# A change to a kernel

A Trainium2 kernel in raw Bass. Each change is traced through the code before it is run; then its result is given, and at the end why.

## The inputs

The reference program's inputs, by name, type and shape:

~~~text
L0_attn_x: float32 [1, 2048, 512]
L0_attn_w_qkv: float32 [1536, 512]
L0_attn_b_qkv: float32 [1536]
L0_attn_w_out: float32 [512, 512]
L0_attn_b_out: float32 [512]
L0_ffn_gate_W_packed: int32 [4096, 256]
L0_ffn_gate_scales: float32 [4096, 16]
L0_ffn_up_W_packed: int32 [4096, 256]
L0_ffn_up_scales: float32 [4096, 16]
L0_ffn_down_W_packed: int32 [512, 2048]
L0_ffn_down_scales: float32 [512, 128]
~~~

## The kernel

This version passes the check below. Parts that the changes do not touch are left out, as marked.

~~~python
from contextlib import ExitStack
import concourse.bass as bass
from concourse import mybir
ALU = mybir.AluOpType
ACT = mybir.ActivationFunctionType
AX = mybir.AxisListType
F32 = mybir.dt.float32
F32R = mybir.dt.float32r
F16 = mybir.dt.float16
BF16 = mybir.dt.bfloat16
I32 = mybir.dt.int32
P = 128
TOKENS = 2048
D = 512
KT = D // P
TB = 512
NTB = TOKENS // TB
# ... lines 18 to 25 left out
HEADS = 16
HD = D // HEADS
TT = TOKENS // P
VCOLS = HD + 1
LANE = 64
SM_SCALE = 1.0 / float(HD) ** 0.5
# ... lines 32 to 36 left out
MASKED = -1e30
def f32(ap):
    return ap.bitcast(F32)
def cols(i, n):
    return slice(i * n, (i + 1) * n)
def split_products(pe, out, w_high, w_low, x_high, x_low, first, last):
    pe.matmul(out, w_high, x_high, start=first, stop=False, skip_group_check=True)
    pe.matmul(out, w_high, x_low, start=False, stop=False, skip_group_check=True)
    return pe.matmul(out, w_low, x_high, start=False, stop=last, skip_group_check=True)
class Norm:
    def __init__(self, nc, ctx, tag, x, x_high, x_low, centred, squares, pairs, std, averager, eps,
                 mean_bank, var_bank, x_loaded):
        def sem(name):
            return ctx.enter_context(nc.semaphore(f"{tag}_{name}"))
# ... lines 51 to 67 left out
    def sum_pairs(self, engine, tb):
# ... lines 69 to 72 left out
        engine.tensor_tensor(self.pairs, self.x[:, 0:2, cols(tb, TB)], self.x[:, 2:4, cols(tb, TB)],
                             ALU.add).then_inc(self.pairs_ready, 1)
    def mean(self, pe, tb):
# ... lines 76 to 80 left out
        for k in range(2):
            last = pe.matmul(self.mean_bank[tb % 2], self.averager[:], self.pairs[:, k, :],
                             start=(k == 0), stop=(k == 1))
        last.then_inc(self.mean_ready, 1)
    def centre(self, dve, tb):
# ... lines 86 to 88 left out
        dve.tensor_tensor(self.centred[tb % 2], self.x[:, :, cols(tb, TB)],
# ... lines 90 to 102 left out
    def variance(self, pe, tb):
# ... lines 104 to 106 left out
        for k in range(2):
            last = pe.matmul(self.var_bank[tb % 2], self.averager[:], self.squares[:, k, :],
                             start=(k == 0), stop=(k == 1))
        last.then_inc(self.variance_ready, 1)
# ... lines 111 to 115 left out
    def scale(self, dve, tb):
# ... lines 117 to 122 left out
    def high(self, act, tb):
        for k in range(KT):
            act.wait_ge(self.normed_ready, KT * tb + k + 1)
            act.activation(self.x_high[:, k, cols(tb, TB)], self.centred[tb % 2][:, k, :], ACT.Copy)\
               .then_inc(self.high_ready, 1)
    def low(self, pool, tb):
        for k in range(KT):
            pool.wait_ge(self.high_ready, KT * tb + k + 1)
            pool.tensor_tensor(self.x_low[:, k, cols(tb, TB)], self.centred[tb % 2][:, k, :],
                               f32(self.x_high[:, k, cols(tb, TB)]), ALU.subtract).then_inc(self.low_ready, 1)
def ffn(nc, tag, x, bank, packed, scales, x_in, x_out):
    with ExitStack() as ctx:
        def sb(name, shape, dtype):
            return ctx.enter_context(nc.sbuf_tensor(f"{tag}_{name}", shape, dtype))
        def sem(name):
            return ctx.enter_context(nc.semaphore(f"{tag}_{name}"))
# ... lines 139 to 144 left out
        with ExitStack() as overlaid:
            def norm_sb(name, shape):
                return overlaid.enter_context(nc.sbuf_tensor(f"{tag}_{name}", shape, F32))
# ... lines 148 to 165 left out
        x_loaded = [sem(f"x_loaded{tb}") for tb in range(NTB)] if x_in is not None else None
        n = Norm(nc, ctx, tag, x, x_high, x_low, [centred0[:, :, :], centred1[:, :, :]],
# ... lines 168 to 185 left out
        block = ctx.enter_context(nc.Block())
        @block.sync
        def _(sp):
# ... lines 189 to 193 left out
            if x_in is not None:
                sp.dma_start(x[:, :, cols(0, TB)], x_in[:, :, cols(0, TB)]).then_inc(x_loaded[0], 16)
            for piece in range(NPIECE):
                load_words(0, piece)
            if x_in is not None:
                for tb in range(1, NTB):
                    sp.dma_start(x[:, :, cols(tb, TB)], x_in[:, :, cols(tb, TB)]).then_inc(x_loaded[tb], 16)
# ... lines 201 to 204 left out
            if x_out is not None:
                for tb in range(NTB):
                    for k in range(KT):
                        st = NTB * (NGROUP - 1) + tb
                        sp.wait_ge(down_free, KT * st + KT + k + 1)
                        sp.dma_start(x_out[:, k, cols(tb, TB)], x[:, k, cols(tb, TB)]).then_inc(stored, 16)
                sp.wait_ge(stored, 16 * NTB * KT)
        @block.tensor
        def _(pe):
            def gate_up_tile(gg, s, tb, m, first=False, norm=False):
                if not first:
                    pe.wait_ge(product_ready, 16 * gg + (8 * s + 2 * tb + m - 1))
                for out, piece in ((gate_bank[m], GATE), (up_bank[m], UP)):
                    if m == 0 and tb == 0:
                        pe.wait_ge(w_low_ready, 6 * gg + (3 * s + piece + 1))
                    for k in range(KT):
                        if norm and m == 0 and piece == GATE:
                            pe.wait_ge(n.low_ready, KT * tb + k + 1)
                        c, b = divmod(k, 2)
                        w = slice(c * GROUP + m * P, c * GROUP + (m + 1) * P)
                        last = split_products(
                            pe, out, w_high[s][:, b, piece, w], w_low[s][:, b, piece, w],
                            x_high[:, k, cols(tb, TB)], x_low[:, k, cols(tb, TB)],
                            k == 0, k == KT - 1)
                last.then_inc(gate_up_ready, 1)
# ... lines 230 to 232 left out
            def down(gg, s, tb):
# ... lines 234 to 236 left out
                for k in range(KT):
                    pe.wait_ge(down_free, 32 * gg + (16 * s + 4 * tb + k + 1))
                    for m in range(2):
                        last = split_products(
                            pe, down_bank[k], w_high[s][:, m, DOWN, cols(k, P)],
                            w_low[s][:, m, DOWN, cols(k, P)],
                            inner[:, tb % 2, m, 0, :], inner[:, tb % 2, m, 1, :], m == 0, m == 1)
                    last.then_inc(down_ready, 1)
            def group(gg, s, last_group):
                for tb in range(NTB):
                    if tb < NTB - 1:
                        gate_up(gg, s, tb + 1)
                    elif not last_group:
# ... lines 250 to 256 left out
            gate_up_tile(0, 0, 0, 0, first=True, norm=True)
            n.mean(pe, 3)
            gate_up_tile(0, 0, 0, 1, first=True)
# ... lines 260 to 278 left out
        def _(dve):
            def unpack(gg, s, piece, first=False):
# ... lines 281 to 296 left out
                if not first:
# ... lines 298 to 302 left out
            def gelu_tiles(gg, s, tb, tiles=range(2), first=False):
                for m in tiles:
# ... lines 305 to 314 left out
                    if not first:
# ... lines 316 to 318 left out
            def add_down(gg, s, tb):
                for k in range(KT):
                    dve.wait_ge(down_ready, 32 * gg + (16 * s + 4 * tb + k + 1))
                    dve.scalar_tensor_tensor(out=x[:, k, cols(tb, TB)], in0=down_bank[k],
                                             scalar=FFN_BACK, in1=x[:, k, cols(tb, TB)],
                                             op0=ALU.mult, op1=ALU.add).then_inc(down_free, 1)
            def group(gg, s, last_group):
                for tb in range(NTB):
                    if tb < NTB - 1:
                        gelu_tiles(gg, s, tb + 1)
                    elif not last_group:
# ... lines 330 to 336 left out
            unpack(0, 0, GATE, first=True)
            n.centre(dve, 0)
            unpack(0, 0, UP, first=True)
            n.sum_square_pairs(dve, 0)
            n.centre(dve, 1)
            n.scale(dve, 0)
            n.sum_square_pairs(dve, 1)
            unpack(0, 0, DOWN)
            n.scale(dve, 1)
            n.centre(dve, 2)
            n.sum_square_pairs(dve, 2)
            gelu_tiles(0, 0, 0, first=True)
            n.centre(dve, 3)
            n.scale(dve, 2)
# ... lines 351 to 353 left out
            dve.wait_ge(n.std_ready, NTB)
            dve.memset(signal[:], 0.0).then_inc(down_free, KT)
            n.scale(dve, 3)
# ... lines 357 to 373 left out
        def _(act):
# ... lines 375 to 379 left out
            def gelu_tiles(gg, s, tb, tiles=range(2), after_down=None):
                for m in tiles:
                    i = 8 * s + 2 * tb + m
                    act.wait_ge(gate_up_ready, 16 * gg + (i + 1))
                    act.activation(square[m], gate_bank[m], ACT.Square, scale=CODE).then_inc(square_ready, 1)
                    act.wait_ge(cubic_ready, 16 * gg + (i + 1))
                    act.activation(square[m], cubic[m], ACT.Tanh, scale=GELU_C * GELU_A * CODE)\
# ... lines 387 to 391 left out
            def group(gg, s, last_group):
                for tb in range(NTB):
                    if tb < NTB - 1:
                        gelu_tiles(gg, s, tb + 1)
                    elif not last_group:
# ... lines 397 to 418 left out
            act.wait_ge(n.low_ready, KT * NTB)
# ... lines 420 to 431 left out
        def _(pool):
# ... lines 433 to 443 left out
            def group(gg, s, last_group):
                for tb in range(NTB):
                    if tb < NTB - 1:
                        gelu_tiles(gg, s, tb + 1)
                    elif not last_group:
# ... lines 449 to 458 left out
            gelu_tiles(0, 0, 0)
            weight_low(0, 0, DOWN)
            n.low(pool, 2)
            gelu_tiles(0, 0, 1)
            n.low(pool, 3)
            gelu_tiles(0, 0, 2)
            weight_low(0, 1, GATE)
            weight_low(0, 1, UP)
            gelu_tiles(0, 0, 3)
            weight_low(0, 1, DOWN)
            gelu_tiles(0, 1, 0)
            group(0, 1, False)
            with pool.Fori(1, NGROUP // 2 - 1) as gg:
                group(gg, 0, False)
                group(gg, 1, False)
            group(NGROUP // 2 - 1, 0, False)
            group(NGROUP // 2 - 1, 1, True)
def tiles_of_block(b):
    diagonal = [4 * b + 3 - j for j in range(4)]
    if b < 2:
        return list(range(4 * b + 4))
    spread = [kt for j in range(4) for kt in (2 * j, 2 * j + 1, diagonal[j])]
    return spread + list(range(8, 4 * b))
LANES = [[(b, kt) for b in lane for kt in tiles_of_block(b)] for lane in ((3, 0), (2, 1))]
TILES = [tile for pair in zip(*LANES) for tile in pair]
BLOCKS = (3, 2, 1, 0)
RANK = {b: BLOCKS.index(b) for b in BLOCKS}
CHUNKS = [(b, qt, c) for b in BLOCKS for qt in range(4 * b, 4 * b + 4) for c in range(b + 1)]
SLOTS = len(TILES)
FIRST_OF_BLOCK = [[tile[0] for tile in TILES].index(b) for b in BLOCKS]
LAST_OF_BLOCK = [max(t for t in range(SLOTS) if TILES[t][0] == b) for b in BLOCKS]
LAST_CHUNK = {b: max(m for m in range(SLOTS) if CHUNKS[m][0] == b) for b in BLOCKS}
BANKS = [(3, 2), (0, 1)]
# ... lines 492 to 511 stand in the diff
    LOAD = 7 * 16
    def __init__(self, nc, ctx, max_bank, qk_parts, v_parts):
        def sb(name, shape, dtype):
            return ctx.enter_context(nc.sbuf_tensor(name, shape, dtype))
        def sem(name):
            return ctx.enter_context(nc.semaphore(name))
        self.queries, self.keys, self.values = [], [], []
        with ExitStack() as overlaid:
            self.norm_centred = overlaid.enter_context(nc.sbuf_tensor("qkv_centred", [P, 2, KT, TB], F32))
            self.norm_pairs = overlaid.enter_context(nc.sbuf_tensor("qkv_pairs", [P, 2, TB], F32))
        self.add_slot(nc, ctx)
        self.max_bank, self.qk_parts, self.v_parts = max_bank, qk_parts, v_parts
        self.chunk_max = sb("chunk_max", [P, 2, 4, NTB], F32)
        self.minus_max = sb("minus_max", [P, 2, 4], F32)
        self.max_parts = sb("max_parts", [P, 2, 4, 2], F32R)
        self.ident = sb("ident", [P, P], F32)
        self.ident_r = sb("ident_r", [P, P], F32R)
        self.ident_b = sb("ident_b", [P, P], BF16)
        self.key_mask = sb("key_mask", [P, P], F32)
        self.query_mask = sb("query_mask", [P, TB], F32)
        self.masked = sb("masked", [P, 2, TB], F32)
        self.token = sb("token", [P, len(DIAGONAL)], F32)
        self.key_mask_b = sb("key_mask_b", [P, P], BF16)
        with ExitStack() as overlaid:
            self.wv = overlaid.enter_context(nc.sbuf_tensor("wv", [P, KT, D], F32))
            self.wv_high = overlaid.enter_context(nc.sbuf_tensor("wv_high", [P, KT, D], F32R))
            self.wv_low = overlaid.enter_context(nc.sbuf_tensor("wv_low", [P, KT, D], F32R))
        self.add_slot(nc, ctx)
        self.filled = sem("filled")
        self.constants_ready = sem("heads_constants_ready")
        self.loaded = [sem(f"head_loaded{i}") for i in range(3)]
        self.max_scores_ready = sem("max_scores_ready")
        self.max_taken = sem("max_taken")
        self.max_steps = sem("max_steps")
        self.max_parts_ready = sem("max_parts_ready")
        self.rows_in_bank = sem("rows_in_bank")
        self.rows_ready = sem("rows_ready")
    def add_slot(self, nc, ctx):
        i = len(self.queries)
        self.queries.append(ctx.enter_context(nc.sbuf_tensor(f"queries{i}", [self.ROWS, TOKENS], F32R)))
        self.keys.append(ctx.enter_context(nc.sbuf_tensor(f"keys{i}", [self.ROWS, TOKENS], F32R)))
        self.values.append(ctx.enter_context(nc.sbuf_tensor(f"values{i}", [P, TT, VCOLS], F32)))
        ctx.enter_context(nc.sbuf_tensor(f"values_pad{i}", [P, TT, HD], F32))
    def fill_ones(self, engine, i):
        engine.memset(f32(self.keys[i][self.STACK:self.ROWS, :]), 1.0).then_inc(self.constants_ready, 1)
        engine.memset(self.values[i][:, :, HD:VCOLS], 1.0).then_inc(self.constants_ready, 1)
    def load(self, sp, h, i):
        for part, row in ((0, 0), (1, HD), (0, 2 * HD)):
            sp.dma_start(f32(self.queries[i][row:row + HD, :]),
                         self.qk_parts[part, bass.ds(h * HD, HD), :]).then_inc(self.loaded[i], 16)
        for part, row in ((0, 0), (0, HD), (1, 2 * HD)):
            sp.dma_start(f32(self.keys[i][row:row + HD, :]),
                         self.qk_parts[part, bass.ds(h * HD + D, HD), :]).then_inc(self.loaded[i], 16)
# ... lines 565 to 574 stand in the diff
            pe.wait_ge(self.rows_ready, 12 * hp + (NTB * s + RANK[j] + 1))
    def max_chunk(self, pe, hp, s, m):
        b, qt, c = CHUNKS[m]
        i = s % 3
        if m == 0:
            pe.wait_ge(self.loaded[i], self.LOAD * hp + self.LOAD * (s // 3 + 1))
        self.wait_for_max_bank(pe, hp, s, ("chunk", m))
        width = TB if c < b else (qt % 4 + 1) * P
        out = self.max_bank[max_bank_of(s, ("chunk", m))]
        last = pe.matmul(out[:, 0:width], self.queries[i][0:self.STACK, cols(qt, P)],
                         self.keys[i][0:self.STACK, c * TB:c * TB + width], start=True, stop=True,
                         skip_group_check=True)
        last.then_inc(self.max_scores_ready, 1)
    def rows(self, pe, hp, s, b):
        pe.wait_ge(self.max_parts_ready, 12 * hp + (4 * s + RANK[b] + 1))
        self.wait_for_max_bank(pe, hp, s, ("rows", b))
        for j in range(4):
            last = pe.matmul(self.max_bank[max_bank_of(s, ("rows", b))][0:2, cols(j, P)],
                             self.max_parts[:, b % 2, j, :], self.ident_r[:],
                             start=True, stop=True, skip_group_check=True)
        last.then_inc(self.rows_in_bank, 1)
    def take_max(self, dve, hp, s, m):
        b, qt, c = CHUNKS[m]
        dve.wait_ge(self.max_scores_ready, 120 * hp + (SLOTS * s + m + 1))
        width = TB if c < b else (qt % 4 + 1) * P
        scores = self.max_bank[max_bank_of(s, ("chunk", m))][:, 0:width]
        chunk_max = self.chunk_max[:, b % 2, qt % 4, c:c + 1]
        if c < b:
            dve.tensor_reduce(chunk_max, scores, AX.X, ALU.max).then_inc(self.max_taken, 1)
        else:
            d = DIAGONAL.index(m)
            if d >= 2:
                dve.wait_ge(self.max_taken, 120 * hp + (SLOTS * s + DIAGONAL[d - 2] + 1))
            elif s >= 1:
                dve.wait_ge(self.max_taken, 120 * hp + (SLOTS * (s - 1) + DIAGONAL[d - 2] + 1))
            dve.memset(self.token[:, d:d + 1], 0.0)
            dve.tensor_tensor_reduce(out=self.masked[:, d % 2, 0:width], in0=scores, in1=self.query_mask[:, TB - width:TB],
                                     scale=1.0, scalar=MASKED, op0=ALU.add, op1=ALU.max,
                                     accum_out=chunk_max).then_inc(self.max_taken, 1)
    def split_max(self, dve, hp, s, b):
        n = 4 * s + RANK[b]
        dve.wait_ge(self.max_taken, 120 * hp + (SLOTS * s + LAST_CHUNK[b] + 1))
        dve.tensor_reduce(self.minus_max[:, b % 2, :], self.chunk_max[:, b % 2, :, 0:b + 1], AX.X, ALU.max,
                          negate=True).then_inc(self.max_steps, 1)
        dve.wait_ge(self.max_steps, 24 * hp + (2 * n + 1))
        if n >= 2:
            dve.wait_ge(self.rows_in_bank, 12 * hp + (n - 1))
        dve.tensor_copy(self.max_parts[:, b % 2, :, 0], self.minus_max[:, b % 2, :]).then_inc(self.max_steps, 1)
        dve.wait_ge(self.max_steps, 24 * hp + (2 * n + 2))
        dve.tensor_tensor(self.max_parts[:, b % 2, :, 1], self.minus_max[:, b % 2, :],
                          f32(self.max_parts[:, b % 2, :, 0]), ALU.subtract).then_inc(self.max_parts_ready, 1)
    def store_rows(self, act, hp, s, b):
        act.wait_ge(self.rows_in_bank, 12 * hp + (4 * s + RANK[b] + 1))
        act.activation(self.queries[s % 3][self.STACK:self.ROWS, cols(b, TB)],
                       self.max_bank[max_bank_of(s, ("rows", b))][0:2, :], ACT.Copy).then_inc(self.rows_ready, 1)
FIRST_MAXIMA = 2 * NTB + 7
LEFT_TO_LAST = 3
def head_items_after(ep, s, tb):
    steps = 2 * KT * NTB - FIRST_MAXIMA
# ... lines 634 to 641 stand in the diff
            return ctx.enter_context(nc.sbuf_tensor(name, shape, dtype))
        def sem(name):
            return ctx.enter_context(nc.semaphore(name))
        ITEM_BANKS = 4
        NTILES = 2 * KT
        wt_high, wt_low = [None, None], [None, None]
        for s in (1, 0):
            wt_high[s] = sb(f"wt_high{s}", [P, KT, P], F32R)
            wt_low[s] = sb(f"wt_low{s}", [P, KT, P], F32R)
        x_high = sb("qkv_x_high", [P, KT, TOKENS], F32R)
        x_low = sb("qkv_x_low", [P, KT, TOKENS], F32R)
        squares = sb("qkv_squares", [P, KT, TB], F32)
        std = sb("qkv_std", [P, TB], F32)
        averager = sb("qkv_averager", [P, P], F32)
        eps = sb("qkv_eps", [P, 1], F32)
        wv, wv_high, wv_low = heads.wv, heads.wv_high, heads.wv_low
        wt = sb("wt", [P, NTILES, KT, P], F32)
        v_bias = sb("v_bias", [P, D], F32)
        qk_bias = sb("qk_bias", [P, NTILES], F32)
        full = sb("full", [P, 2, TB], F32)
        parts = sb("parts", [P, ITEM_BANKS, 2, TB], F32R)
        n = Norm(nc, ctx, "qkv", x, x_high, x_low, [heads.norm_centred[:, tb, :, :] for tb in range(2)],
                 squares, heads.norm_pairs[:], std, averager, eps, bank[4:6], bank[6:8], None)
        wv_loaded = sem("wv_loaded")
        bias_loaded = sem("bias_loaded")
        wt_loaded = sem("wt_loaded")
        wv_high_ready = sem("wv_high_ready")
        wv_low_ready = sem("wv_low_ready")
        wt_high_ready = sem("wt_high_ready")
        wt_low_ready = sem("wt_low_ready")
        item_ready = sem("item_ready")
        full_ready = sem("full_ready")
        part_high_ready = sem("part_high_ready")
        part_low_ready = sem("part_low_ready")
        stored = [sem(f"parts_stored{s}") for s in range(ITEM_BANKS)]
        block = ctx.enter_context(nc.Block())
        @block.sync
        def _(sp):
# ... lines 680 to 683 left out
            for tt in range(TT):
                sp.wait_ge(full_ready, tt + 1)
                sp.dma_start(v_parts[:, :, tt, :].rearrange("h p c -> p h c"),
                             f32(parts[:, tt % ITEM_BANKS, 0, :]).rearrange("p (h c) -> p h c", c=HD))\
                  .then_inc(stored[tt % ITEM_BANKS], 16)
            def store_tile(ep, s, tb):
                sp.wait_ge(part_low_ready, 8 * ep + (4 * s + tb + 1))
                sp.dma_start(
                    qk_parts[:, bass.ds(P * ep + s * D, P), cols(tb, TB)].rearrange("l e t -> e l t"),
                    f32(parts[:, tb])).then_inc(stored[tb], 16)
            for s in range(2):
                for tb in range(NTB):
                    store_tile(0, s, tb)
            for i in range(ITEM_BANKS):
                sp.wait_ge(stored[i], 16 * (TT + 2 * NTB) // ITEM_BANKS)
            heads.load(sp, 0, 0)
            for s in range(2):
                for tb in range(NTB):
                    store_tile(1, s, tb)
            heads.load(sp, 1, 1)
            with sp.Fori(2, NTILES // 2) as ep:
                for s in range(2):
                    for tb in range(NTB):
                        store_tile(ep, s, tb)
            for s in range(ITEM_BANKS):
                sp.wait_ge(stored[s], 16 * (TT + NTILES * NTB) // ITEM_BANKS)
        @block.tensor
        def _(pe):
            def value_items(tts):
                for tt in tts:
                    tb, token_tile = divmod(tt, NTB)
                    if tt >= ITEM_BANKS:
                        pe.wait_ge(full_ready, tt - ITEM_BANKS + 1)
                    for k in range(KT):
                        if token_tile == 0:
                            pe.wait_ge(n.low_ready, KT * tb + k + 1)
                        pe.matmul(bank[tt % ITEM_BANKS], x_high[:, k, cols(tt, P)], wv_high[:, k, :],
                                  start=(k == 0), stop=False)
                        pe.matmul(bank[tt % ITEM_BANKS], x_low[:, k, cols(tt, P)], wv_high[:, k, :],
                                  start=False, stop=False)
                        last = pe.matmul(bank[tt % ITEM_BANKS], x_high[:, k, cols(tt, P)], wv_low[:, k, :],
                                         start=False, stop=(k == KT - 1))
                    last.then_inc(item_ready, 1)
# ... lines 727 to 738 left out
            value_items(range(8, TT))
            for ep in range(NTILES // 2):
                for s in range(2):
                    pe.wait_ge(wt_low_ready, 2 * ep + (s + 1))
                    for tb in range(NTB):
                        pe.wait_ge(full_ready, 8 * ep + (TT + 4 * s + tb - ITEM_BANKS + 1))
                        for k in range(KT):
                            last = split_products(pe, bank[tb], wt_high[s][:, k, :], wt_low[s][:, k, :],
                                                  x_high[:, k, cols(tb, TB)], x_low[:, k, cols(tb, TB)],
                                                  k == 0, k == KT - 1)
                        last.then_inc(item_ready, 1)
                        for kind, j in head_items_after(ep, s, tb):
                            if kind == "chunk":
                                if j == 0:
                                    pe.wait_ge(heads.constants_ready, 7)
                                heads.max_chunk(pe, 0, 0, j)
                            else:
                                heads.rows(pe, 0, 0, j)
        @block.vector
        def _(dve):
# ... lines 759 to 772 left out
            n.scale(dve, 0)
            n.sum_square_pairs(dve, 1)
            n.scale(dve, 1)
# ... lines 776 to 781 left out
            n.scale(dve, 2)
            n.sum_square_pairs(dve, 3)
            value_items(range(4, 8))
            n.scale(dve, 3)
            value_items(range(8, TT))
# ... lines 787 to 790 left out
            dve.tensor_copy(heads.ident_b[:], heads.ident[:]).then_inc(heads.constants_ready, 1)
            dve.tensor_copy(heads.key_mask_b[:], heads.key_mask[:]).then_inc(heads.constants_ready, 1)
            for ep in range(NTILES // 2):
                for s in range(2):
                    for tb in range(NTB):
                        i = TT + 4 * s + tb
# ... lines 797 to 802 left out
                        for kind, j in head_items_after(ep, s, tb):
                            if kind == "chunk":
                                heads.take_max(dve, 0, 0, j)
                                if j == LAST_CHUNK[CHUNKS[j][0]]:
                                    heads.split_max(dve, 0, 0, CHUNKS[j][0])
        @block.scalar
        def _(act):
            def tile_high(ep, s):
                act.wait_ge(item_ready, 8 * ep + (TT + 4 * (s - 1)))
                act.activation(wt_high[s][:], wt[:, bass.ds(2 * ep + s, 1), :, :].rearrange("p o k c -> p (o k) c"),
                               ACT.Copy).then_inc(wt_high_ready, 1)
            def pair(ep, last_pair):
                for s in range(2):
                    if not (last_pair and s == 1):
                        tile_high(ep + s, 1 - s)
                    for tb in range(NTB):
                        i = TT + 4 * s + tb
# ... lines 820 to 823 left out
                        for kind, j in head_items_after(ep, s, tb):
                            if kind == "rows":
                                heads.store_rows(act, 0, 0, j)
# ... lines 827 to 846 left out
        def _(pool):
# ... lines 848 to 853 left out
            def pair(ep, last_pair):
                for s in range(2):
                    if not (last_pair and s == 1):
                        tile_low(ep + s, 1 - s)
                    for tb in range(NTB):
# ... lines 859 to 885 left out
class OutProjection:
    def __init__(self, nc, ctx):
        def sb(name, shape, dtype):
            return ctx.enter_context(nc.sbuf_tensor(name, shape, dtype))
        def sem(name):
            return ctx.enter_context(nc.semaphore(name))
# ... lines 892 to 906 left out
    def inverse_tile(self, heads):
        per_row = len(heads) * TOKENS // P
        first = heads[0] * TOKENS // P
        return self.inverse_all[:, first:first + per_row], per_row
HPT = P // HD
# ... lines 912 to 914 left out
def load_from_heads(queue, o, o_heads, tb, tiles, loaded):
    queue.dma_start(o.from_heads[:, tb % 2, tiles, :],
                    o_heads.rearrange("(k p) t -> p k t", p=P)[:, tiles, cols(tb, TB)]).then_inc(loaded, 16)
def load_inverse(queue, o, inverses, tb, k, loaded):
    queue.dma_start(o.inverse[:, tb % 2, k, :],
                    inverses[cols(k, HPT), cols(tb, TB)].unsqueeze(1).broadcast_to([HPT, HD, TB]))\
         .then_inc(loaded, 16)
def move_sums(queue, o, dram, heads, to_chip, moved):
    tile, per_row = o.inverse_tile(heads)
    rows = dram[heads[0]:heads[-1] + 1].rearrange("h t -> (h t)").rearrange("(a t) -> a t", t=per_row)
    queue.dma_start(tile if to_chip else rows, rows if to_chip else tile).then_inc(moved, 16)
def attention(nc, bank, o_heads, sums, inverses, w_out, b_out, heads, o):
    with ExitStack() as ctx:
        def sb(name, shape, dtype):
            return ctx.enter_context(nc.sbuf_tensor(name, shape, dtype))
        def sem(name):
            return ctx.enter_context(nc.semaphore(name))
        heads.add_slot(nc, ctx)
        ROWS, queries, keys, values = heads.ROWS, heads.queries, heads.keys, heads.values
        probs = sb("probs", [P, RING, TB], F32)
        heads_out = sb("heads_out", [LANE + VCOLS, 2, TB], F32)
        start = sb("start", [P, 3], F32)
        score_bank, out_bank = bank[0:SCORE_BANKS], [bank[3], bank[7]]
        scores_ready = sem("scores_ready")
        probs_ready = sem("probs_ready")
# ... lines 940 to 942 left out
        block = ctx.enter_context(nc.Block())
        @block.sync
        def _(sp):
            def store(h0, s, banks=range(2)):
                for e in banks:
                    sp.wait_ge(out_free, 2 * h0 + (2 * s + e + 1 + 2))
                    for lane in (1, 0):
                        b = BANKS[e][lane]
                        row = lane * LANE
                        sp.dma_start(o_heads[bass.ds(h0 * HD + s * HD, HD), cols(b, TB)],
                                     heads_out[row:row + HD, e, :]).then_inc(out_stored[e], 16)
                        sp.dma_start(sums[bass.ds(h0 + s, 1), cols(b, TB)],
                                     heads_out[row + HD:row + VCOLS, e, :]).then_inc(out_stored[e], 16)
            heads.load(sp, 2, 2)
            sp.dma_start(o.wo[:], w_out).then_inc(o.wo_loaded, 16)
            sp.dma_start(o.out_bias[:], b_out).then_inc(o.bias_loaded, 16)
            with sp.Fori(0, HEADS // 3 - 1) as hp:
                for s in range(3):
                    store(3 * hp, s)
                    heads.load(sp, 3 * hp + (s + 3), s)
            store(HEADS - 4, 0)
            heads.load(sp, HEADS - 1, 0)
            for i in range(2):
                sp.wait_ge(out_stored[i], 64 * (len(EARLY_HEADS) + 1))
            move_sums(sp, o, sums, EARLY_HEADS, True, o.sums_loaded)
            for tb in range(2):
                load_from_heads(sp, o, o_heads, tb, slice(0, EARLY), o.early_loaded[tb])
            store(HEADS - 4, 1)
            store(HEADS - 4, 2)
            sp.wait_ge(o.inverse_ready, 1)
            move_sums(sp, o, inverses, EARLY_HEADS, False, o.inverse_stored)
            store(HEADS - 4, 3, [0])
            sp.wait_ge(o.inverse_stored, 16)
            for tb in range(2):
                for k in range(EARLY):
                    load_inverse(sp, o, inverses, tb, k, o.early_loaded[tb])
            store(HEADS - 4, 3, [1])
            for i in range(2):
# ... lines 981 to 1005 stand in the diff
                if t in FIRST_OF_BLOCK:
                    pe.wait_ge(out_free, 6 * hp + (2 * s + BANK_OF[b] + 1))
                if t % BATCH == 0:
                    pe.wait_ge(probs_ready, 120 * hp + (SLOTS * s + t + BATCH))
# ... lines 1010 to 1035 stand in the diff
            head(HEADS // 3, 0, False)
# ... lines 1037 to 1047 stand in the diff
                    head(hp, s)
            dve.wait_ge(o.sums_loaded, 16)
            early, _ = o.inverse_tile(EARLY_HEADS)
# ... lines 1051 to 1081 stand in the diff
            act.wait_ge(o.wo_loaded, 16)
            act.activation(o.wo_high[:], o.wo[:], ACT.Copy).then_inc(o.wo_high_ready, 1)
            head(HEADS // 3, 0, False)
        @block.gpsimd
        def _(pool):
            pool.memset(start[:, 0:1], 0.0).then_inc(out_free, 2)
            pool.memset(start[:, 1:2], 0.0).then_inc(out_stored[0], 64)
            pool.memset(start[:, 2:3], 0.0).then_inc(out_stored[1], 64)
            pool.wait_ge(o.wo_high_ready, 1)
            pool.tensor_tensor(o.wo_low[:], o.wo[:], f32(o.wo_high[:]), ALU.subtract).then_inc(o.wo_low_ready, 1)
STEPS = [(tb, k) for tb in range(2) for k in range(EARLY)] + [(tb, k) for tb in range(2) for k in range(EARLY, KT)]
STEPS += [(tb, k) for tb in range(2, NTB) for k in range(KT)]
def steps_to(tb, k):
    return STEPS.index((tb, k)) + 1
def project_out(nc, x, bank, o_heads, sums, inverses, o):
    with ExitStack() as ctx:
        def sb(name, shape, dtype):
            return ctx.enter_context(nc.sbuf_tensor(name, shape, dtype))
        def sem(name):
            return ctx.enter_context(nc.semaphore(name))
        from_heads, inverse = o.from_heads, o.inverse
        normed_high = sb("normed_high", [P, 2, KT, TB], F32R)
        normed_low = sb("normed_low", [P, 2, KT, TB], F32R)
        block_loaded = [sem(f"block_loaded{i}") for i in range(2)]
        inverse_loaded = [sem(f"inverse_loaded{i}") for i in range(2)]
        scaled = sem("scaled")
        scaled_high = sem("scaled_high")
        scaled_low = sem("scaled_low")
        out_tile_ready = sem("out_tile_ready")
        x_updated = sem("x_updated")
        block = ctx.enter_context(nc.Block())
        @block.sync
        def _(sp):
            for tb in range(2):
                load_from_heads(sp, o, o_heads, tb, slice(EARLY, KT), block_loaded[tb])
            for tb in range(2, NTB):
# ... lines 1118 to 1122 left out
            for tb in range(2, NTB):
# ... lines 1124 to 1127 left out
        def _(pe):
            def step(tb, k, f, last_of_tile):
                last = split_products(pe, bank[(KT * tb + f) % 8], o.wo_high[:, k, cols(f, P)],
                                      o.wo_low[:, k, cols(f, P)], normed_high[:, tb % 2, k, :],
                                      normed_low[:, tb % 2, k, :], k == 0, k == KT - 1)
                if last_of_tile:
                    last.then_inc(out_tile_ready, 1)
# ... lines 1135 to 1139 left out
            for tb in range(2, NTB):
# ... lines 1141 to 1147 left out
        def _(dve):
            def scale(tb, k):
# ... lines 1150 to 1158 left out
            def update(tb):
                for f in range(KT):
                    t = KT * tb + f
                    dve.wait_ge(out_tile_ready, t + 1)
                    dve.scalar_tensor_tensor(out=x[:, f, cols(tb, TB)], in0=bank[t % 8],
                                             scalar=o.out_bias[:, f:f + 1], in1=x[:, f, cols(tb, TB)],
                                             op0=ALU.add, op1=ALU.add).then_inc(x_updated, 1)
            for tb, k in STEPS[:EARLY]:
                scale(tb, k)
# ... lines 1168 to 1170 left out
            for tb, k in STEPS[EARLY:2 * KT]:
                scale(tb, k)
            dve.wait_ge(o.bias_loaded, 16)
            for tb in range(NTB):
                if tb + 2 < NTB:
                    for k in range(KT):
                        scale(tb + 2, k)
# ... lines 1178 to 1199 left out
def attend(nc, x, bank, w_v, b_v, w_qk, b_qk, w_out, b_out, qk_parts, v_parts, o_heads, sums, inverses):
    with ExitStack() as ctx:
        heads = Heads(nc, ctx, bank[4:7], qk_parts, v_parts)
        project_in(nc, x, bank, w_v, b_v, w_qk, b_qk, qk_parts, v_parts, heads)
        o = OutProjection(nc, ctx)
        attention(nc, bank, o_heads, sums, inverses, w_out, b_out, heads, o)
        project_out(nc, x, bank, o_heads, sums, inverses, o)
def build(nc, x_in, packed, scales, w_v, b_v, w_qk, b_qk, w_out, b_out, out):
    def scratch(name, shape):
        return nc.dram_tensor(name, shape, F32, kind="Internal").ap()
    qk_parts = scratch("qk_parts", (2, 2 * D, TOKENS))
    v_parts = scratch("v_parts", (HEADS, P, TT, HD))
# ... lines 1212 to 1214 left out
    with ExitStack() as ctx:
        x = ctx.enter_context(nc.sbuf_tensor("x", [P, KT, TOKENS], F32))
        psum = ctx.enter_context(nc.psum_tensor("psum", [P, 8, TB], F32))
# ... lines 1218 to 1221 left out
def laid_out(L0_attn_x, L0_attn_w_qkv, L0_attn_b_qkv, L0_attn_w_out, L0_attn_b_out,
# ... lines 1223 to 1255 left out
    return {name: np.ascontiguousarray(a) for name, a in arrays.items()}
def kernel(**inputs):
# ... lines 1258 to 1262 left out
    args = [nc.dram_tensor(name, a.shape, mybir.dt.from_np(a.dtype), kind="ExternalInput").ap()
            for name, a in arrays.items()]
    out = nc.dram_tensor("out", (P, KT, TOKENS), F32, kind="ExternalOutput").ap()
# ... lines 1266 to 1269 left out
~~~

## The check

Each version is built for the chip and then run in the instruction-level simulator with its race detector on. The run must end, and the outputs must be finite and agree with the reference within bounds. A version can fail by a data race, a semaphore race, a deadlock, NaN or inf, wrong values, a read of memory that it has not written, or a refusal by the build. The simulator fills memory that was never written with NaN and refuses most reads of bytes that still belong to an earlier tile.

## Change 1, to the kernel above

~~~diff
--- before.py
+++ after.py
@@ -492,20 +492,32 @@
 BANK_OF = {b: e for e, pair in enumerate(BANKS) for b in pair}
 BANK_DONE = [max(t for t in range(SLOTS) if BANK_OF[TILES[t][0]] == e) for e in range(2)]
 SCORE_BANKS = 3
-BATCH = 4
-AHEAD = 4
-RING = AHEAD + BATCH
-ROWS_AFTER = 4
-def chunks_of_slot(t):
-    return [m for m in range(SLOTS) if m * (SLOTS - ROWS_AFTER) // SLOTS == t]
-MAXED_AT = {[t for t in range(SLOTS) if LAST_CHUNK[b] in chunks_of_slot(t)][0]: b for b in BLOCKS}
-ROWS_AT = {t + ROWS_AFTER: b for t, b in MAXED_AT.items()}
+BATCH = 8
+AHEAD = BATCH
+RING = 3 * BATCH
+DIAGONAL_TILES = [t for t in range(SLOTS) if TILES[t][1] >= 4 * TILES[t][0]]
+ORDER = [t for j in range(0, SLOTS, BATCH)
+         for t in sorted(range(j, j + BATCH), key=lambda t: (t in DIAGONAL_TILES, t not in DIAGONAL_TILES and t % 2, t))]
+FIRST_SCORE = [u for u in range(SLOTS) if TILES[ORDER[u]][0] not in [TILES[t][0] for t in ORDER[:u]]]
+ROWS_AT = {0: 1, 8: 0, 16: 3, 32: 2}
+OWN_ROWS = (1, 0)
 ITEMS = [item for t in range(SLOTS)
-         for item in [("chunk", m) for m in chunks_of_slot(t)] + ([("rows", ROWS_AT[t])] if t in ROWS_AT else [])]
+         for item in ([("rows", ROWS_AT[t])] if t in ROWS_AT else []) + [("chunk", t)]]
+ITEMS_BEFORE = [item for item in ITEMS if item[0] == "chunk" or item[1] not in OWN_ROWS]
 MAX_BANKS = 3
 DIAGONAL = [m for m in range(SLOTS) if CHUNKS[m][2] == CHUNKS[m][0]]
+def place_of(s, item):
+    during = s if item[0] == "rows" and item[1] in OWN_ROWS else s - 1
+    if during < 0:
+        return ITEMS_BEFORE.index(item)
+    return len(ITEMS_BEFORE) + len(ITEMS) * during + ITEMS.index(item)
+def item_at(place):
+    if place < len(ITEMS_BEFORE):
+        return ITEMS_BEFORE[place], 0
+    during, i = divmod(place - len(ITEMS_BEFORE), len(ITEMS))
+    return ITEMS[i], during + (ITEMS[i][0] == "chunk" or ITEMS[i][1] not in OWN_ROWS)
 def max_bank_of(s, item):
-    return (len(ITEMS) * s + ITEMS.index(item)) % MAX_BANKS
+    return place_of(s, item) % MAX_BANKS
 class Heads:
     STACK = 3 * HD
     ROWS = STACK + 2
@@ -565,10 +577,10 @@
         sp.dma_start(self.values[i][:, :, 0:HD],
                      self.v_parts[bass.ds(h, 1)].rearrange("o p t c -> (o p) t c")).then_inc(self.loaded[i], 16)
     def wait_for_max_bank(self, pe, hp, s, item):
-        before = len(ITEMS) * s + ITEMS.index(item) - MAX_BANKS
+        before = place_of(s, item) - MAX_BANKS
         if before < 0:
             return
-        (kind, j), s = ITEMS[before % len(ITEMS)], before // len(ITEMS)
+        (kind, j), s = item_at(before)
         if kind == "chunk":
             pe.wait_ge(self.max_taken, 120 * hp + (SLOTS * s + j + 1))
         else:
@@ -634,8 +646,8 @@
     i = 2 * NTB * ep + NTB * s + tb - FIRST_MAXIMA
     if i < 0:
         return []
-    end = len(ITEMS) if i == steps - 1 else len(ITEMS) * (i + 1) // (steps + LEFT_TO_LAST)
-    return ITEMS[len(ITEMS) * i // (steps + LEFT_TO_LAST):end]
+    end = len(ITEMS_BEFORE) if i == steps - 1 else len(ITEMS_BEFORE) * (i + 1) // (steps + LEFT_TO_LAST)
+    return ITEMS_BEFORE[len(ITEMS_BEFORE) * i // (steps + LEFT_TO_LAST):end]
 def project_in(nc, x, bank, w_v, b_v, w_qk, b_qk, qk_parts, v_parts, heads):
     with ExitStack() as ctx:
         def sb(name, shape, dtype):
@@ -981,25 +993,28 @@
                 sp.wait_ge(out_stored[i], 64 * (HEADS + 1))
         @block.tensor
         def _(pe):
-            def scores(hp, s, t, first=False):
-                b, kt = TILES[t]
+            def score_bank_of(s, u):
+                return score_bank[(SLOTS * s + u) % SCORE_BANKS]
+            def scores(hp, s, u, first=False):
+                b, kt = TILES[ORDER[u]]
                 i = s % 3
-                if t in FIRST_OF_BLOCK:
+                if u in FIRST_SCORE:
                     pe.wait_ge(heads.rows_ready, 12 * hp + (4 * s + RANK[b] + 1))
-                    if s == 2 and t == 0:
+                    if s == 2 and u == 0:
                         pe.wait_ge(heads.constants_ready, 9)
-                if not (first and t < SCORE_BANKS):
-                    pe.wait_ge(probs_ready, 120 * hp + (SLOTS * s + t - SCORE_BANKS + 1))
+                if not (first and u < SCORE_BANKS):
+                    pe.wait_ge(probs_ready, 120 * hp + (SLOTS * s + u - SCORE_BANKS + 1))
                 q0 = max(b * TB, kt * P)
                 width = (b + 1) * TB - q0
-                out = score_bank[(SLOTS * s + t) % SCORE_BANKS]
-                last = pe.matmul(out[:, 0:width], keys[i][0:ROWS, cols(kt, P)],
+                last = pe.matmul(score_bank_of(s, u)[:, 0:width], keys[i][0:ROWS, cols(kt, P)],
                                  queries[i][0:ROWS, q0:q0 + width], start=True, stop=(kt < 4 * b),
                                  skip_group_check=True)
-                if kt >= 4 * b:
-                    last = pe.matmul(out[:, 0:P], heads.ident_b[:], heads.key_mask_b[:],
-                                     start=False, stop=True, skip_group_check=True)
-                last.then_inc(scores_ready, 1)
+                if kt < 4 * b:
+                    last.then_inc(scores_ready, 1)
+            def masks(s, u):
+                for v in (u - 1, u):
+                    pe.matmul(score_bank_of(s, v)[:, 0:P], heads.ident_b[:], heads.key_mask_b[:],
+                              start=False, stop=True, skip_group_check=True).then_inc(scores_ready, 1)
             def with_values(hp, s, t):
                 b, kt = TILES[t]
                 i = s % 3
@@ -1010,26 +1025,28 @@
                 off = max(0, kt * P - b * TB)
                 row = t % 2 * LANE
                 last = pe.matmul(out_bank[BANK_OF[b]][row:row + VCOLS, off:TB], values[i][:, kt, :],
-                                 probs[:, t % RING, 0:TB - off], start=(t in FIRST_OF_BLOCK),
+                                 probs[:, (SLOTS * s + t) % RING, 0:TB - off], start=(t in FIRST_OF_BLOCK),
                                  stop=(t in LAST_OF_BLOCK), skip_group_check=True)
                 if t in BANK_DONE:
                     last.then_inc(out_ready, 1)
             def head(hp, s, has_next):
                 for t in range(SLOTS):
-                    if t + AHEAD < SLOTS:
-                        scores(hp, s, t + AHEAD)
-                    elif has_next:
-                        scores(hp, s + 1, t + AHEAD - SLOTS)
+                    if t in ROWS_AT and (has_next or ROWS_AT[t] in OWN_ROWS):
+                        heads.rows(pe, hp, s + (ROWS_AT[t] not in OWN_ROWS), ROWS_AT[t])
+                    of, u = divmod(t + AHEAD, SLOTS)
+                    if has_next or of == 0:
+                        scores(hp, s + of, u)
                     if has_next:
-                        for m in chunks_of_slot(t):
-                            heads.max_chunk(pe, hp, s + 1, m)
-                        if t in ROWS_AT:
-                            heads.rows(pe, hp, s + 1, ROWS_AT[t])
+                        heads.max_chunk(pe, hp, s + 1, t)
+                    if (has_next or of == 0) and ORDER[u] in DIAGONAL_TILES and ORDER[u] % 2 == 1:
+                        masks(s + of, u)
                     if t % BATCH == BATCH - 1:
-                        for u in range(t + 1 - BATCH, t + 1):
-                            with_values(hp, s, u)
-            for t in range(AHEAD):
-                scores(0, 0, t, first=True)
+                        for v in range(t + 1 - BATCH, t + 1):
+                            with_values(hp, s, v)
+            for u in range(AHEAD):
+                scores(0, 0, u, first=True)
+                if ORDER[u] in DIAGONAL_TILES and ORDER[u] % 2 == 1:
+                    masks(0, u)
             with pe.Fori(0, HEADS // 3) as hp:
                 for s in range(3):
                     head(hp, s, True)
@@ -1037,11 +1054,10 @@
         @block.vector
         def _(dve):
             def head(hp, s):
-                for t in range(SLOTS):
-                    for m in chunks_of_slot(t):
-                        heads.take_max(dve, hp, s + 1, m)
-                    if t in MAXED_AT:
-                        heads.split_max(dve, hp, s + 1, MAXED_AT[t])
+                for m in range(SLOTS):
+                    heads.take_max(dve, hp, s + 1, m)
+                    if m == LAST_CHUNK[CHUNKS[m][0]]:
+                        heads.split_max(dve, hp, s + 1, CHUNKS[m][0])
             heads.fill_ones(dve, 2)
             with dve.Fori(0, HEADS // 3) as hp:
                 for s in range(3):
@@ -1051,31 +1067,30 @@
             dve.reciprocal(early, early).then_inc(o.inverse_ready, 1)
         @block.scalar
         def _(act):
-            def exps(hp, s, t):
+            def exps(hp, s, u):
+                t = ORDER[u]
                 b, kt = TILES[t]
                 width = TB - max(0, kt * P - b * TB)
-                act.wait_ge(scores_ready, 120 * hp + (SLOTS * s + t + 1))
-                source = score_bank[(SLOTS * s + t) % SCORE_BANKS][:, 0:width]
-                act.activation(probs[:, t % RING, 0:width], source, ACT.Exp, scale=SM_SCALE)\
-                   .then_inc(probs_ready, 1)
+                act.wait_ge(scores_ready, 120 * hp + (SLOTS * s + u + 1))
+                act.activation(probs[:, (SLOTS * s + t) % RING, 0:width], score_bank[(SLOTS * s + u) % SCORE_BANKS][:, 0:width],
+                               ACT.Exp, scale=SM_SCALE).then_inc(probs_ready, 1)
             def take_out(hp, s, e):
                 act.wait_ge(out_ready, 6 * hp + (2 * s + e + 1))
                 act.wait_ge(out_stored[e], 192 * hp + 64 * (s + 1))
                 act.activation(heads_out[:, e, :], out_bank[e][0:LANE + VCOLS, :], ACT.Copy).then_inc(out_free, 1)
             def head(hp, s, has_next):
                 for t in range(SLOTS):
-                    if t + AHEAD < SLOTS:
-                        exps(hp, s, t + AHEAD)
-                    elif has_next:
-                        exps(hp, s + 1, t + AHEAD - SLOTS)
-                    if has_next and t in ROWS_AT:
-                        heads.store_rows(act, hp, s + 1, ROWS_AT[t])
+                    if t in ROWS_AT and (has_next or ROWS_AT[t] in OWN_ROWS):
+                        heads.store_rows(act, hp, s + (ROWS_AT[t] not in OWN_ROWS), ROWS_AT[t])
+                    of, u = divmod(t + AHEAD, SLOTS)
+                    if has_next or of == 0:
+                        exps(hp, s + of, u)
                     if t % BATCH == BATCH - 1:
                         for e in range(2):
                             if t - BATCH < BANK_DONE[e] <= t:
                                 take_out(hp, s, e)
-            for t in range(AHEAD):
-                exps(0, 0, t)
+            for u in range(AHEAD):
+                exps(0, 0, u)
             with act.Fori(0, HEADS // 3) as hp:
                 for s in range(3):
                     head(hp, s, True)
~~~

### Trace

1. The hunks, in order.
- Constants: `BATCH` 4 to 8, `AHEAD` 4 to 8, `RING` 8 to 24. `ORDER`, `FIRST_SCORE`, `ROWS_AT`, `OWN_ROWS`, `ITEMS`, `ITEMS_BEFORE`, `place_of` and `item_at` are new or rebuilt.
- `wait_for_max_bank`: the predecessor now comes from `item_at`. It waits on `max_taken` or `rows_ready` and guards `max_bank`.
- `head_items_after`: walks `ITEMS_BEFORE`.
- PE attention: scores in `ORDER`, separate `masks`, probs slot `(SLOTS*s+t) % RING`, `rows` at new slots, partly for the current head.
- DVE: one chunk per slot, with `split_max` right after a block's last chunk.
- ACT: exps in `ORDER`, and `store_rows` moved before exps.

2. The tables. Lane 0 is block 3 (16 tiles) then block 0 (4). Lane 1 is block 2 (12) then block 1 (8), so `SLOTS` = 40. Diagonal tiles are t = 4,5,10,11,16,17,22,23 and 32..39. `ORDER` is 0,2,6,1,3,7,4,5 | 8,12,14,9,13,15,10,11 | 18,20,19,21,16,17,22,23 | 24,26,28,30,25,27,29,31 | 32..39. `FIRST_SCORE` = 0,3,28,32.

3. Can the delayed masks upset `scores_ready`? Each diagonal even tile is followed directly by its odd one. At u=6 and u=7 (t=4,5) neither score increments. `masks(s, 7)` then increments for v=6 and v=7, so the count stays in u order. `score_bank_of(s, v)` gives two different banks of three, and each mask adds with `start=False` to columns its own score matmul has just written. Every batch ends on an odd tile, so `with_values` never comes between the scores and masks of a pair. PE matmuls complete in program order, as the Trainium skill's TensorE page states. The masks are sound.

4. Is the probs ring reused too early? Scores for batch j+1 follow the `with_values` of batch j-1 on PE, and exps wait for those scores. Ring 24 overwrites batch j-2, already consumed. 40·3 = 120 is a multiple of 24, so the slot is consistent over `hp`. `with_values` at t%8==0 waits for t+8 exps, the whole permuted batch. This closes.

5. Rows before scores? `LAST_CHUNK` is 15, 27, 35, 39 for blocks 3,2,1,0. Rows 3 come at slot 16 and rows 2 at slot 32 of the previous head. Rows 1 and 0 come at slots 0 and 8 of the own head. Scores need them at u=0 (slot 32), u=3 (slot 35), u=28 (slot 20) and u=32 (slot 24). `rows_ready` rises in rank order 0,1,2,3. `split_max` waits on `rows_in_bank >= n-1`: block 1 at chunk 35 needs rows 3 from slot 16, and block 3 of the next head at chunk 15 needs rows 1 from slot 0. No cycle appears.

6. Out banks. `BANK_DONE` is 30 and 39, so `take_out` falls at slots 31 and 39. `out_free` starts at 2, and head s asks for 2s+1 and 2s+2. Both are reachable. Loading slot `s` follows the store of head s, whose own rows were written long before.

7. Bank places. `ITEMS` has 44 entries: rows1 at 0, chunks 0..7 at 1..8, rows0 at 9, chunk 8 at 10, and so on. `ITEMS_BEFORE` has 42. One `hp` trip adds 132 places, a multiple of 3. First trip: rows 1 of head 0 is place 42, predecessor 39, chunk 37 with s=0, `max_taken >= 120*hp + 38`, met. Chunk 2 of head 1 is place 45, predecessor 42, rows 1 of head 0, met by ACT at slot 0. A middle trip works too: rows 0 at slot 8 is place 51, predecessor 48, `ITEMS[6]` = chunk 5 with s = 0+1, issued at slot 5 of the same head.

8. The last head, `head(HEADS // 3, 0, False)`, has hp=5 and s=0. Does every predecessor exist there? PE runs `heads.rows` when `has_next or ROWS_AT[t] in OWN_ROWS`, so rows 1 at slot 0 and rows 0 at slot 8 are issued. `max_chunk` is issued only `if has_next`. Rows 1 waits for 600+38 = 638, which is met. Rows 0 calls `wait_for_max_bank(pe, 5, 0, ("rows", 0))`: place 51, before 48, `item_at(48)` = chunk 5, s=1. The wait is `max_taken >= 120*5 + (40*1 + 5 + 1)` = 646.

9. How far does `max_taken` rise? Each `take_max` increments it once. Projection supplies 40 for head 0. The DVE loop `Fori(0, HEADS // 3)` with three heads supplies 15·40 = 600. After it DVE goes to `dve.wait_ge(o.sums_loaded, 16)`. The total is 640. The printed Pool block seeds only `out_free` and `out_stored`. An earlier offset on `max_taken` would undermine the exact waits in `take_max`. PE therefore stops at slot 8 of head 15, before scores u=16. ACT then waits for `rows_in_bank` of rows 0, and the stores of head 15 never get their `out_free`. In the old text the last head issued no rows, so this wait is new.

10. Space. Probs grows from 16384 to 49152 bytes per partition. A total from printed uses is x 32768, three slots of 20544 = 61632, small head buffers 8480, probs 49152 and heads_out 4096. The output projection, as its use suggests, adds wo thrice 24576, from_heads and inverse 32768, and inverse_all and bias 1040. The sum is 214512, against about 212,800 if the 16 KiB scratch is reserved. The declarations of `OutProjection` and the construction of `nc` are left out, so neither the sizes nor the scratch reservation can be fixed. A refusal stays possible, unproved.

11. `head_items_after` slices `ITEMS_BEFORE` from 0 to 42 without gaps. PE, DVE and ACT share it, and rows 3 follows chunk 15. This is fine.

12. Weighing. The wait for 646 against a final 640 fails on every schedule once the kernel builds. The build's space limit is the only rival and rests on unseen lines. The forecast is a hang of PE in the last head.

Verdict before the run: it deadlocks (chance of passing: 3 in 100).

### Result

The version was refused by the build.

~~~text
AssertionError: ran out of SBUF while allocating tensor heads_out (dt.float32[97, 2, 512]); need 4096B, have 2400B (base=226944, top=229344)
  line 1235, in build: attend(nc, x, bank, w_v, b_v, w_qk, b_qk, w_out, b_out, qk_parts, v_parts, o_heads, sums, inverses)
  line 1220, in attend: attention(nc, bank, o_heads, sums, inverses, w_out, b_out, heads, o)
  line 947, in attention: heads_out = sb("heads_out", [LANE + VCOLS, 2, TB], F32)
  line 941, in sb: return ctx.enter_context(nc.sbuf_tensor(name, shape, dtype))
~~~

## Trying a fix

The build stops at `heads_out`: it needs 4096 B, and 2400 B remain between base 226944 and top 229344. `probs`, allocated just before it, is `[P, RING, TB]` in four-byte elements, so `RING = 3 * BATCH` takes 24·2048 = 49152 B, against 16384 B before the change. Step 10 left this refusal unproved. A repair must free at least 1696 B plus room for `start`. `RING` must hold two batches, 16 slots, and divide the 120 tiles of an `hp` trip; 16 does not, 20 does and frees 8192 B. Shrinking `BATCH` would undo the aim. Behind it lies the hang of steps 8 and 9: in the last head rows 0 waits for `max_taken` 646, final 640. There the bank's last real user is rows 1, at place 42, released by `rows_ready`.

~~~diff
--- before.py
+++ after.py
@@ -495,5 +495,5 @@
 BATCH = 8
 AHEAD = BATCH
-RING = 3 * BATCH
+RING = SLOTS // 2
 DIAGONAL_TILES = [t for t in range(SLOTS) if TILES[t][1] >= 4 * TILES[t][0]]
 ORDER = [t for j in range(0, SLOTS, BATCH)
@@ -598,7 +598,10 @@
                          skip_group_check=True)
         last.then_inc(self.max_scores_ready, 1)
-    def rows(self, pe, hp, s, b):
+    def rows(self, pe, hp, s, b, has_next=True):
         pe.wait_ge(self.max_parts_ready, 12 * hp + (4 * s + RANK[b] + 1))
-        self.wait_for_max_bank(pe, hp, s, ("rows", b))
+        if has_next or b == OWN_ROWS[0]:
+            self.wait_for_max_bank(pe, hp, s, ("rows", b))
+        else:
+            pe.wait_ge(self.rows_ready, 12 * hp + (4 * s + RANK[OWN_ROWS[0]] + 1))
         for j in range(4):
             last = pe.matmul(self.max_bank[max_bank_of(s, ("rows", b))][0:2, cols(j, P)],
@@ -1033,5 +1036,5 @@
                 for t in range(SLOTS):
                     if t in ROWS_AT and (has_next or ROWS_AT[t] in OWN_ROWS):
-                        heads.rows(pe, hp, s + (ROWS_AT[t] not in OWN_ROWS), ROWS_AT[t])
+                        heads.rows(pe, hp, s + (ROWS_AT[t] not in OWN_ROWS), ROWS_AT[t], has_next)
                     of, u = divmod(t + AHEAD, SLOTS)
                     if has_next or of == 0:
~~~

`probs` falls to 40960 B, so 10592 B remain for `heads_out` and `start`. An exp of batch j+1 overwrites a tile at least 20 back, hence before batch j, and `with_values` has read it before the scores that the exp awaits. Rows 0 of head 15 waits for `rows_ready` 63, which ACT supplies after rows 1 at slot 0. The risk is a further fault in the reordered attention, which this refusal kept from running; the traced waits weigh against it. Chance of passing: 86 in 100.

The patched version passed the check.

The pass confirms that the patched version fits in SBUF and that its last head ends; the version was not run on a chip. The patch cures the refusal for the check and adds no order to the ring. It gives up four spare slots of `RING` and keeps the batches of 8. The new wait stands only in the last head. No run tested that hunk alone, so the hang of steps 8 and 9 stays argued, not shown.

## Why change 1 failed

The deciding rule is the space limit. The build places each buffer behind those still open and refuses one that would pass the top. The Trainium skill's SBUF page gives trn2 224 KiB per partition, part of it reserved for DMA descriptors. Before the change the ring had 8 slots, which left room for both later buffers, and 8 also divides 120.

On a chip. The build refuses this version, so no program exists and nothing reaches a chip.

The trace in hindsight. Steps 10 and 12 went wrong. Step 10 summed 214512 bytes against about 212,800, an excess of about 1,700, yet closed with "A refusal stays possible, unproved". It doubted the reservation, which the Trainium skill's SBUF page states. The printed uses suggest the output projection's large shapes, and unseen buffers could only add to the sum. Its 8480 for the small head buffers holds on recount. The build stands before any wait, so this overflow should have led step 12.

The second fault, in steps 8 and 9, holds on recount, but no run shows that hang for the failing version. The patched version lacks that wait: with `has_next` false, rows 0 waits instead for `rows_ready` of rows 1, the last user of that bank (places 42 and 51 are both 0 modulo 3).

To carry over. When a change multiplies a ring's depth, add up SBUF in bytes from the shapes and uses printed, with the 16 KiB descriptor scratch counted; a sum already above the limit goes ahead of any fault met at run time.
